# Tensor engine warm-up matmuls around the hand-over from the first expert layer to the state-space layer

A Trainium2 kernel in raw Bass, reviewed for correctness before it was run.

## The reference

~~~python
import numpy as np
import jax
import jax.numpy as jnp
def _softmax(x, axis=-1):
    return jax.nn.softmax(x, axis=axis)
def _gelu(x):
    return jax.nn.gelu(x, approximate=True)
def _silu(x):
    return jax.nn.silu(x)
def _sigmoid(x):
    return jax.nn.sigmoid(x)
def _layernorm(x, axis=-1, eps=1e-05):
    m = jnp.mean(x, axis=axis, keepdims=True)
    v = jnp.var(x, axis=axis, keepdims=True)
    return (x - m) / jnp.sqrt(v + eps)
def _scatter_add(tgt, idx, src, axis=0):
    return tgt.at[idx].add(src)
def _segment_sum(src, seg, n):
    return jax.ops.segment_sum(src, seg, n)
kernel_name = 'mk_macaron_d1_jaxref_r8_5de910'
def setup_inputs(seed: int=0):
    np.random.seed(seed)
    _w = jnp.asarray
    def _L0_attn_setup():
        import jax, jax.numpy as jnp
        import numpy as np
        BATCH, SEQ, D_MODEL, STATE_DIM = (8, 256, 128, 128)
        def _cayley_circulant_eigenvalues(a_params, n):
            half_n = n // 2
            a_full = jnp.zeros((n,), dtype=a_params.dtype)
            a_full = a_full.at[1:half_n].set(a_params[:half_n - 1])
            a_full = a_full.at[half_n + 1:].set(-a_params[:half_n - 1][::-1])
            omega = jnp.fft.fft(a_full).imag
            w2 = omega * omega
            denom = 1.0 + w2
            return ((1.0 - w2) / denom + 1j * (-2.0 * omega / denom)).astype(jnp.complex64)
        key = jax.random.key(seed)
        k1, k2, k3, k4 = jax.random.split(key, 4)
        u = jax.random.normal(k1, (BATCH, SEQ, D_MODEL), dtype=jnp.float32)
        a_params = jax.random.normal(k2, (STATE_DIM // 2,), dtype=jnp.float32) * 0.1
        B_w = jax.random.normal(k3, (STATE_DIM, D_MODEL), dtype=jnp.float32) / np.sqrt(D_MODEL).astype(np.float32)
        C_w = jax.random.normal(k4, (D_MODEL, STATE_DIM), dtype=jnp.float32) / np.sqrt(STATE_DIM).astype(np.float32)
        D = jnp.zeros((D_MODEL,), dtype=jnp.float32)
        return {'u': u, 'a_params': a_params, 'B_w': B_w, 'C_w': C_w, 'D': D}
    _L0_attn_in = _L0_attn_setup()
    def _L0_ffn_setup():
        import jax, jax.numpy as jnp
        import numpy as np
        B, S, D = (4, 256, 128)
        E = 8
        F = 512
        T = B * S
        CAP = 160
        key = jax.random.key(seed)
        k1, k2, k3, k4 = jax.random.split(key, 4)
        inputs = jax.random.normal(k1, (B, S, D), dtype=jnp.float32)
        gate_w = jax.random.normal(k2, (D, E), dtype=jnp.float32) / np.sqrt(D)
        w1 = jax.random.normal(k3, (E, D, F), dtype=jnp.float32) / np.sqrt(D)
        w2 = jax.random.normal(k4, (E, F, D), dtype=jnp.float32) / np.sqrt(F)
        return {'inputs': inputs, 'gate_w': gate_w, 'w1': w1, 'w2': w2}
    _L0_ffn_in = _L0_ffn_setup()
    _d = {'L0_attn_u': _L0_attn_in['u'], 'L0_attn_a_params': _L0_attn_in['a_params'], 'L0_attn_B_w': _L0_attn_in['B_w'], 'L0_attn_C_w': _L0_attn_in['C_w'], 'L0_attn_D': _L0_attn_in['D'], 'L0_ffn_gate_w': _L0_ffn_in['gate_w'], 'L0_ffn_w1': _L0_ffn_in['w1'], 'L0_ffn_w2': _L0_ffn_in['w2']}
    _x0 = _d['L0_attn_u']
    _d['L0_attn_u'] = jax.random.normal(jax.random.fold_in(jax.random.key(seed), 1), (8, 512, 128), dtype=_x0.dtype)
    del _x0
    return _d
def reference(L0_attn_u, L0_attn_a_params, L0_attn_B_w, L0_attn_C_w, L0_attn_D, L0_ffn_gate_w, L0_ffn_w1, L0_ffn_w2):
    def _L0_attn_ref(u, a_params, B_w, C_w, D):
        import jax, jax.numpy as jnp
        import numpy as np
        BATCH, SEQ, D_MODEL, STATE_DIM = (8, 256, 128, 128)
        def _cayley_circulant_eigenvalues(a_params, n):
            half_n = n // 2
            a_full = jnp.zeros((n,), dtype=a_params.dtype)
            a_full = a_full.at[1:half_n].set(a_params[:half_n - 1])
            a_full = a_full.at[half_n + 1:].set(-a_params[:half_n - 1][::-1])
            omega = jnp.fft.fft(a_full).imag
            w2 = omega * omega
            denom = 1.0 + w2
            return ((1.0 - w2) / denom + 1j * (-2.0 * omega / denom)).astype(jnp.complex64)
        n = B_w.shape[0]
        lambdas = _cayley_circulant_eigenvalues(a_params, n)
        Bu = jnp.einsum('bsd,nd->bsn', u, B_w)
        def step(h, bu_t):
            Wh = jnp.fft.ifft(lambdas * jnp.fft.fft(h.astype(jnp.float32))).real.astype(h.dtype)
            h_new = Wh + bu_t
            return (h_new, h_new)
        h0 = jnp.zeros((u.shape[0], n), dtype=u.dtype)
        _, hs = jax.lax.scan(step, h0, jnp.swapaxes(Bu, 0, 1))
        y = jnp.einsum('sbn,dn->bsd', hs, C_w) + D * u
        return y
    def _L0_ffn_ref(inputs, gate_w, w1, w2):
        import jax, jax.numpy as jnp
        import numpy as np
        B, S, D = (4, 256, 128)
        E = 8
        F = 512
        T = B * S
        CAP = 160
        tokens = inputs.reshape(-1, D)
        logits = tokens @ gate_w
        probs = jax.nn.softmax(logits, axis=-1)
        expert_idx = jnp.argmax(probs, axis=-1)
        mask1 = jax.nn.one_hot(expert_idx, E, dtype=tokens.dtype)
        pos = (jnp.cumsum(mask1, axis=0) - 1.0).astype(jnp.int32)
        sec_mask = mask1[:, :, None] * jax.nn.one_hot(pos, CAP, dtype=tokens.dtype)
        combine_weights = probs[:, :, None] * sec_mask
        expert_input = jnp.einsum('tec,td->ecd', sec_mask, tokens)
        h = jax.nn.relu(jnp.einsum('ecd,edf->ecf', expert_input, w1))
        expert_output = jnp.einsum('ecf,efd->ecd', h, w2)
        out = jnp.einsum('tec,ecd->td', combine_weights, expert_output)
        return out.reshape(inputs.shape)
    x = L0_attn_u
    x = x + 0.5 * _L0_ffn_ref(_layernorm(x, axis=-1), L0_ffn_gate_w, L0_ffn_w1, L0_ffn_w2)
    x = x + _L0_attn_ref(_layernorm(x, axis=-1), L0_attn_a_params, L0_attn_B_w, L0_attn_C_w, L0_attn_D)
    x = x + 0.5 * _L0_ffn_ref(_layernorm(x, axis=-1), L0_ffn_gate_w, L0_ffn_w1, L0_ffn_w2)
    return x
_drawn_inputs = setup_inputs
def setup_inputs(seed=0):
    import zlib
    import numpy as np
    out = dict(_drawn_inputs(seed))
    spreads = {'L0_attn_D': (0.0, 0.8)}
    factors = {}
    for name, (base, spread) in spreads.items():
        noise = np.random.default_rng([zlib.crc32(name.encode()), seed]).standard_normal(out[name].shape)
        drawn = base * np.exp(spread * noise) if base else spread * noise
        out[name] = jnp.asarray(drawn.astype(out[name].dtype))
    for name, factor in factors.items():
        out[name] = (out[name] * factor).astype(out[name].dtype)
    return out
~~~

## The kernel before

This version passed the check below.

Parts that the change does not touch are left out, as marked.

~~~python
import concourse.bass as bass
from concourse import mybir
from contextlib import ExitStack
def macaron_moe_ssm_kernel(nc, x_in, x_turned, a_params, b_w, c_w_turned, d_skip, gate_w, w1, w2, const_center, const_early, const_late, out):
    F32, F16, BF16, I16, I32, U32 = (mybir.dt.float32, mybir.dt.float16, mybir.dt.bfloat16, mybir.dt.int16,
                                     mybir.dt.int32, mybir.dt.uint32)
    ALU, ACT, AX = mybir.AluOpType, mybir.ActivationFunctionType, mybir.AxisListType.X
    NB, SEQ, D = x_in.shape
    E, _, F = w1.shape
    P = 128
    T = NB * SEQ
    TB = SEQ // P
    NT = T // P
    CAP = 160
    SLOTS = E * CAP
    NS = SLOTS // P
    FC = F // P
    HC = FC // 2
    Q = 32
    SW = 64
    NSTRIP = SLOTS // SW
    PIECES = [[(0, NB)], [(0, 3), (3, 6), (6, NB)]]
    TURNED = [(0, 4), (4, NB - 1)]
    HALF = NT // 2
    WARM_START, WARM_SLOTS, WARM_SSM = 5, 9, 8
    SKIP = 2.0 * T
    EPS = 1e-5
    ctx = ExitStack()
    with ctx:
        def sb(name, shape, dt=F32):
            return ctx.enter_context(nc.sbuf_tensor(name, shape, dt))
        def sem(name):
            return ctx.enter_context(nc.semaphore(name))
        bank = [ctx.enter_context(nc.psum_tensor(f"bank{i}", [P, 512], F32)) for i in range(8)]
        center = sb("center", [P, P])
        ce = sb("ce", [P, const_early.shape[1]])
        cl = sb("cl", [P, const_late.shape[1]])
        at = [0]
        def part(n):
            at[0] += n
            return ce[:, at[0] - n:at[0]]
        ident, sines = part(P), part(P)
        tri_less_one, rev, iota_place, iota_strip, token_code = part(P), part(E), part(SW), part(NSTRIP), part(NT)
        basis_in, basis_out, basis_turned = cl[:, 0:2 * P], cl[:, 2 * P:3 * P], cl[:, 3 * P:4 * P]
        tri_bf = sb("tri_bf", [P, P], BF16)
        rev_bf = sb("rev_bf", [P, E], BF16)
        token_half = sb("token_half", [P, NT], F16)
        strip_no = sb("strip_no", [P, NSTRIP, NT], I16)
        place_no = sb("place_no", [P, SW, NT], I16)
        warm_in = sb("warm_in", [P, SEQ], BF16)
        ones_bf = sb("ones_bf", [P, P], BF16)
        restart = [[sb(f"restart{n}_{k}", [P, E, (b1 - b0) * TB], BF16) for k, (b0, b1) in enumerate(PIECES[n])]
                   for n in range(2)]
        eps = sb("eps", [P, 1])
        par = sb("par", [P // 2, 1])
        bw = sb("bw", [P, D])
        cwT = sb("cwT", [P, D])
        dsk = sb("dsk", [P, D])
        gate = sb("gate", [P, E])
        gate_c = sb("gate_c", [P, Q])
        w1s = sb("w1s", [P, E, F])
        w2s = sb("w2s", [P, E, FC, D])
        xt = sb("xt", [P, T])
        x1 = sb("x1", [P, NT, D])
        x2 = sb("x2", [P, NT, D])
        xT = sb("xT", [P, 2, SEQ])
        lgT = sb("lgT", [P, 2, SEQ])
        top = sb("top", [P, NT])
        is_top = sb("is_top", [P, NT, E], BF16)
        key = sb("key", [P, NT, E], BF16)
        top_key = sb("top_key", [P, NT])
        chosen = [[sb(f"chosen{n}_{k}", [P, E, (b1 - b0) * TB], BF16) for k, (b0, b1) in enumerate(PIECES[n])]
                  for n in range(2)]
        counted = [[sb(f"counted{n}_{k}", [P, E, (b1 - b0) * TB], BF16) for k, (b0, b1) in enumerate(PIECES[n])]
                   for n in range(2)]
        own_count = sb("own_count", [P, E, NT])
        count = sb("count", [P, NT])
        over = sb("over", [P, NT])
        slot_f = sb("slot_f", [P, NT])
        slot_i = sb("slot_i", [P, NT], I16)
        split_i = sb("split_i", [P, 2, NT], I16)
        hot_place = sb("hot_place", [P, SW, NT], F16)
        hot_strip = sb("hot_strip", [P, NSTRIP, NT], F16)
        hot_tok = sb("hot_tok", [P, NSTRIP, NT], F16)
        unfilled = sb("unfilled", [SW, NSTRIP])
        below = sb("below", [SW, NSTRIP])
        tok_low = sb("tok_low", [SW, NSTRIP])
        tok_high = sb("tok_high", [SW, NSTRIP])
        tok = sb("tok", [P, NS], U32)
        xg = sb("xg", [P, NS, D])
        xc = sb("xc", [P, NS, D])
        xcT = sb("xcT", [P, SLOTS])
        gstat = sb("gstat", [P, NS, 6])
        gmv = sb("gmv", [P, NS, 2])
        gsd = sb("gsd", [P, NS])
        table_load = sb("table_load", [P, 2])
        grs = sb("grs", [P, NS])
        lg = sb("lg", [P, NS, E])
        lgx = sb("lgx", [P, NS])
        pe_ = sb("prob_e", [P, NS, E])
        psm = sb("prob_sum", [P, NS])
        prc = sb("prob_rc", [P, NS])
        gscale = sb("gscale", [P, NS])
        hT = sb("hT", [P, 2, FC, CAP])
        eoT = sb("eoT", [P, SLOTS])
        xnew = sb("xnew", [P, NS, D])
        om = sb("om", [P, 4])
        ct = sb("ct", [P, SEQ + 1])
        st = sb("st", [P, SEQ + 1])
        tmp = sb("tmp", [P, 2, SEQ // 2])
        bt = sb("bt", [P, 2 * P])
        g1 = sb("g1", [P, D])
        g2 = sb("g2", [P, D])
        sstat = sb("sstat", [P, 2, TB, 6])
        smv = sb("smv", [P, 2, TB, 2])
        ssd = sb("ssd", [P, 2, TB])
        srs = sb("srs", [P, 2, TB])
        snb = sb("snb", [P, 2, TB])
        u = sb("u", [P, 2, TB, D])
        ud = sb("ud", [P, TB, D])
        w = sb("w", [P, 2, TB, D])
        uT = sb("uT", [P, 2, SEQ])
        vq = sb("vq", [P, SEQ])
        va = sb("va", [P, SEQ])
        vb = sb("vb", [P, SEQ])
        z = sb("z", [P, SEQ])
        zc = sb("zc", [P, 2, SEQ])
        zs = sb("zs", [P, 2, SEQ])
        x1_dram = nc.dram_tensor("x1_scratch", [T, D], F32, kind="Internal").ap()
        x_rows = x_in.rearrange("b s d -> (b s) d")
        out_rows = out.rearrange("b s d -> (b s) d")
        def tiles(rows, b):
            return rows[b * SEQ:(b + 1) * SEQ, :].rearrange("(c p) d -> p c d", p=P)
        warm_set, eps_set, place_set, d_center = sem("warm_set"), sem("eps_set"), sem("place_set"), sem("d_center")
        d_early, d_late, d_gate, d_par, d_bw, d_cw, d_dsk = (sem(f"d_{n}") for n in
                                                             ("early", "late", "gate", "par", "bw", "cw", "dsk"))
        d_w1 = [sem(f"d_w1_{i}") for i in range(2)]
        d_w2 = [sem(f"d_w2_{i}") for i in range(2)]
        d_xt = [sem(f"d_xt{b}") for b in range(NB)]
        d_x1 = [sem(f"d_x1_{b}") for b in range(NB)]
        d_fill = sem("d_fill")
        d_gather = [sem(f"d_gather{j}") for j in range(NS)]
        d_scatter = sem("d_scatter")
        d_out = sem("d_out")
        pool_set, pool_chain, dve_chain = sem("pool_set"), sem("pool_chain"), sem("dve_chain")
        set_ps, set_sb = sem("set_ps"), sem("set_sb")
        gate_ps, gate_sb, omega_ps, tables = sem("gate_ps"), sem("gate_sb"), sem("omega_ps"), sem("tables")
        xT_ps, xT_sb, logits = sem("xT_ps"), sem("xT_sb"), sem("logits")
        lgT_ps, lgT_sb = sem("lgT_ps"), sem("lgT_sb")
        def piece(n, k):
            return n * len(PIECES[0]) + k
        def hot_parts(n, k):
            t0, t1 = (b * TB for b in PIECES[n][k])
            return [(t0, (t0 + t1) // 2), ((t0 + t1) // 2, t1)] if n == 0 else [(t0, t1)]
        marked, ranked, rank_read, hot, placed, indexed = (sem(n) for n in ("marked", "ranked", "rank_read", "hot",
                                                                            "placed", "indexed"))
        centered, slotT_ps, slotT_sb, slot_logits = (sem(n) for n in ("centered", "slotT_ps", "slotT_sb", "slot_logits"))
        gvar, gsd_r, lg_r, pe_r = (sem(n) for n in ("gvar", "gsd_r", "lg_r", "pe_r"))
        h_ps, h_sb, eo_ps, eo_sb, row_ps, row_sb = (sem(n) for n in ("h_ps", "h_sb", "eo_ps", "eo_sb", "row_ps", "row_sb"))
        svar, ssd_r, snb_r, u_r, ud_r, w_r = (sem(n) for n in ("svar", "ssd_r", "snb_r", "u_r", "ud_r", "w_r"))
        uT_ps, uT_sb, v_ps, vq_sb, va_r, vb_r, z_r = (sem(n) for n in ("uT_ps", "uT_sb", "v_ps", "vq_sb", "va_r", "vb_r", "z_r"))
        zc_r, zs_r, y_ps, x2_r = (sem(n) for n in ("zc_r", "zs_r", "y_ps", "x2_r"))
        def experts_before(j):
            return -(-(j + 1) * P // CAP)
        def tiles_before(e):
            return -(-(e + 1) * CAP // P)
        pe_steps = [(s[0], int(s[1])) for s in
                    "i0 x1 i1 x2 u0 i2 u1 i3 d0 i4 l0 l1 i5 d1 l2 i6 u2 l3 i7 i8 d2 i9 u3 l4 l5 l6 l7 l8 l9 u4 d3 o0 o1 u5 d4".split()]
        dve_steps = [(s[0], int(s[1])) for s in "i0 i1 i2 i3 i4 i5 d0 i6 i7 d1 i8 i9 d2 p7 l0 f0 d3".split()]
        pe_steps += [(s[0], int(s[1])) for s in "o2 o3 u6 d5 o4 o5 u7 d6 o6 o7 d7 o8 o9".split()]
        dve_steps += [(s[0], int(s[1])) for s in "o0 o1 d4 o2 p8 o3 d5 o4 o5 d6 o6 o7 d7 o8 o9".split()]
        act_steps = [(s[0], int(s[1])) for s in
                     "i0 i1 u0 i2 u1 i3 i4 i5 i6 u2 i7 i8 g0 i9 u3 u4 e0 u5 u6 u7".split()]
        block = ctx.enter_context(nc.Block())
        @block.sync
        def _(sp):
            sp.dma_start(center[:, :], const_center).then_inc(d_center, 16)
            for b in range(NB):
                sp.dma_start(xt[:, b * SEQ:(b + 1) * SEQ], x_turned[:, b * SEQ:(b + 1) * SEQ]).then_inc(d_xt[b], 16)
            sp.dma_start(bw[:, :], b_w).then_inc(d_bw, 16)
            sp.dma_start(cwT[:, :], c_w_turned).then_inc(d_cw, 16)
            sp.dma_start(cl[:, :], const_late).then_inc(d_late, 16)
            for i in range(2):
                h = slice(i * E // 2, (i + 1) * E // 2)
                sp.dma_start(w1s[:, h, :], w1[h].rearrange("e d f -> d e f")).then_inc(d_w1[i], 16)
                for e in range(i * E // 2, (i + 1) * E // 2):
                    sp.dma_start(w2s[:, e, :, :], w2[e].rearrange("(c p) d -> p c d", p=P)).then_inc(d_w2[i], 16)
            sp.dma_start(dsk[:, :], d_skip.partition_broadcast(P)).then_inc(d_dsk, 16)
            sp.wait_ge(d_gather[NS - 1], 16)
            sp.dma_start(x1_dram, x_rows).then_inc(d_fill, 16)
            sp.wait_ge(d_fill, 16)
            sp.wait_ge(d_scatter, 16 * NS)
            for b in range(NB):
                sp.dma_start(x1[:, b * TB:(b + 1) * TB, :], tiles(x1_dram, b)).then_inc(d_x1[b], 16)
            for b in range(NB):
                sp.wait_ge(x2_r, b + 1)
                sp.dma_start(tiles(out_rows, b), x2[:, b * TB:(b + 1) * TB, :]).then_inc(d_out, 16)
            sp.wait_ge(d_out, 16 * NB)
            sp.wait_ge(d_scatter, 16 * NS * 2)
        @block.gpsimd
        def _(pool):
            links = [0]
            def link(ins):
                links[0] += 1
                ins.then_inc(pool_chain, 1)
                pool.wait_ge(pool_chain, links[0])
            nc.gpsimd.memset(ones_bf[:, :], 1.0)
            nc.gpsimd.memset(warm_in[:, :], 1.0).then_inc(warm_set, 1)
            nc.gpsimd.memset(eps[:, :], EPS).then_inc(eps_set, 1)
            for n in range(2):
                for mask in restart[n]:
                    link(nc.gpsimd.memset(mask[:, :, :], 1.0))
                    nc.gpsimd.memset(mask[:, :, 0:1], 0.0)
            pool.wait_ge(d_early, 16)
            nc.gpsimd.tensor_copy(rev_bf[:, :], rev)
            nc.gpsimd.tensor_copy(tri_bf[:, :], tri_less_one).then_inc(pool_set, 1)
            nc.gpsimd.tensor_copy(strip_no[:, :, :], iota_strip.unsqueeze(2).broadcast_to([P, NSTRIP, NT]))
            nc.gpsimd.tensor_copy(token_half[:, :], token_code).then_inc(pool_set, 1)
            nc.gpsimd.memset(xg[:, :, :], 0.0).then_inc(pool_set, 1)
            def gather(n):
                pool.wait_ge(indexed, n + 1)
                pool.wait_ge(pool_set, 3)
                if n == 1:
                    pool.wait_ge(d_out, 16 * NB)
                    pool.wait_ge(row_sb, NS)
# ... lines 226 to 356 left out
        def _(dve):
# ... lines 358 to 362 left out
            V = nc.vector
# ... lines 364 to 526 left out
                dve.wait_ge(ssd_r, b + 1)
                if b >= 2:
                    dve.wait_ge(u_r, b - 1)
                link(V.reciprocal(srs[:, b % 2, :], ssd[:, b % 2, :]))
                V.scalar_tensor_tensor(snb[:, b % 2, :], smv[:, b % 2, :, 0], -1.0, srs[:, b % 2, :],
                                       ALU.mult, ALU.mult).then_inc(snb_r, 1)
            def add_back(b):
                dve.wait_ge(y_ps, b + 1)
                dve.wait_ge(w_r, b + 1)
                V.tensor_tensor(x2[:, b * TB:(b + 1) * TB, :], bank[6][:, :].rearrange("p (c d) -> p c d", c=TB),
                                w[:, b % 2, :, :], ALU.add).then_inc(x2_r, 1)
            for i in range(-2, NB + 1):
                if 0 <= i < NB:
                    dve.wait_ge(v_ps, i + 1)
                    V.tensor_tensor(va[:, :], bank[4][:, :], ct[:, 0:SEQ], ALU.mult).then_inc(va_r, 1)
                if i + 2 < NB:
                    stats(i + 2)
                if i >= 1:
                    add_back(i - 1)
                if i + 2 < NB:
                    shift(i + 2)
                if 0 <= i < NB:
                    dve.wait_ge(va_r, i + 1)
                    dve.wait_ge(vb_r, i + 1)
                    if i >= 1:
                        dve.wait_ge(zs_r, i)
                    V.tensor_tensor_scan(z[:, :], va[:, :], vb[:, :], 0.0, ALU.add, ALU.add).then_inc(z_r, 1)
                    dve.wait_ge(z_r, i + 1)
                    if i >= 2:
                        dve.wait_ge(y_ps, i - 1)
                    V.tensor_tensor(zc[:, i % 2, :], z[:, :], ct[:, 0:SEQ], ALU.mult).then_inc(zc_r, 1)
                for k, (_, b1) in enumerate(PIECES[1][:-1]):
                    if i == b1 + 1:
                        mark(1, k)
                    if i == b1 + 2:
                        make_hot(1, k)
            mark(1, len(PIECES[1]) - 1)
            make_hot(1, len(PIECES[1]) - 1)
            index(1)
            slots(1)
        @block.tensor
        def _(pe):
            M = nc.tensor.matmul
            def keep_warm(n):
                for _ in range(n):
                    M(bank[4][:, :], ones_bf[:, :], warm_in[:, :], start=True, stop=True)
            pe.wait_ge(warm_set, 1)
            keep_warm(WARM_START)
            pe.wait_ge(d_center, 16)
            pe.wait_ge(d_gate, 16)
            M(bank[5][:, 0:E], center[:, :], gate[:, :], start=True, stop=True).then_inc(gate_ps, 1)
            keep_warm(1)
            pe.wait_ge(gate_sb, 1)
            def omega():
                pe.wait_ge(d_early, 16)
                pe.wait_ge(d_par, 16)
                M(bank[5][:, E:E + 1], sines[0:P // 2, :], par[:, :], start=True, stop=True).then_inc(omega_ps, 1)
            def turn_x2(b):
                pe.wait_ge(x2_r, b + 1)
                if b >= 1:
                    pe.wait_ge(xT_sb, b)
                for c in range(TB):
                    ins = nc.tensor.transpose(bank[1][:, c * P:(c + 1) * P], x2[:, b * TB + c, :], ident)
                ins.then_inc(xT_ps, 1)
            def gate_turned(k):
                for j, b in enumerate(range(*TURNED[k])):
                    pe.wait_ge(d_xt[b], 16)
                    ins = M(bank[2 + k][j * Q:(j + 1) * Q, :], gate_c[:, :], xt[:, b * SEQ:(b + 1) * SEQ],
                            start=True, stop=True)
                    if b + 1 < TURNED[k][1]:
                        keep_warm(2)
                ins.then_inc(lgT_ps, 1)
                keep_warm(2)
            def turn_logits(k):
                rows = (TURNED[k][1] - TURNED[k][0]) * Q
                pe.wait_ge(lgT_sb, k + 1)
                for c in range(TB):
                    ins = nc.tensor.transpose(bank[2 + k][:, c * rows:(c + 1) * rows],
                                              lgT[0:rows, k, c * P:(c + 1) * P], ident[0:rows, 0:rows])
                ins.then_inc(logits, 1)
            def gate_last():
                pe.wait_ge(d_xt[NB - 1], 16)
                for c in range(TB):
                    t = (NB - 1) * TB + c
                    ins = M(bank[1][:, c * E:(c + 1) * E], xt[:, t * P:(t + 1) * P], gate_c[:, 0:E],
                            start=True, stop=True)
                ins.then_inc(logits, 1)
            def gate_x2(b):
                k = [b0 <= b < b1 for b0, b1 in PIECES[1]].index(True)
                pe.wait_ge(xT_sb, b + 1)
                if k >= 2 and b == PIECES[1][k][0]:
                    pe.wait_ge(rank_read, piece(1, k - 2) + 1)
                for c in range(TB):
                    t = (b - PIECES[1][k][0]) * TB + c
                    ins = M(bank[2 + k % 2][:, t * E:(t + 1) * E], xT[:, b % 2, c * P:(c + 1) * P], gate_c[:, 0:E],
                            start=True, stop=True)
                ins.then_inc(logits, 1)
            def rank(n, k):
                wd = (PIECES[n][k][1] - PIECES[n][k][0]) * TB
                pe.wait_ge(marked, piece(n, k) + 1)
                q = bank[2 + k % 2][:, 0:wd * E].rearrange("p (e t) -> p e t", e=E)
                for before in range(k):
                    last = (PIECES[n][before][1] - PIECES[n][before][0]) * TB - 1
                    M(q, ones_bf[:, :], counted[n][before][:, :, last:last + 1].broadcast_to([P, E, wd]),
                      start=(before == 0), stop=False)
                M(q, ones_bf[:, :], counted[n][k][:, :, :], start=(k == 0), stop=False)
                M(q, tri_bf[:, :], chosen[n][k][:, :, :], start=False, stop=True).then_inc(ranked, 1)
            def place(n, k):
                for part_no, (t0, t1) in enumerate(hot_parts(n, k)):
                    pe.wait_ge(hot, sum(len(hot_parts(m, j)) for m, j in ((0, 0), (1, 0), (1, 1), (1, 2)) if (m, j) < (n, k))
                               + part_no + 1)
                    for t in range(t0, t1):
                        ins = M(bank[7][0:SW, 0:NSTRIP], hot_place[:, :, t], hot_tok[:, :, t],
                                start=(t == 0), stop=(t == NT - 1))
                if k == len(PIECES[n]) - 1:
                    ins.then_inc(placed, 1)
            def slots(n):
                for kind, i in pe_steps:
                    if kind == "x":
                        keep_warm(i)
                    elif kind == "i":
                        pe.wait_ge(centered, n * NS + i + 1)
                        if i >= 2:
                            pe.wait_ge(slotT_sb, n * NS + i - 1)
                        nc.tensor.transpose(bank[i % 2][:, 0:P], xc[:, i, :], ident)\
                            .then_inc(slotT_ps, 1)
                    elif kind == "l":
                        pe.wait_ge(slotT_sb, n * NS + i + 1)
                        pe.wait_ge(indexed, n + 1)
                        ins = M(bank[2][:, i * E:(i + 1) * E], xcT[:, i * P:(i + 1) * P], gate[:, :], start=True, stop=True)
                        if i == NS - 1:
                            ins.then_inc(slot_logits, 1)
                    elif kind == "u":
                        if n == 0 and i % (E // 2) == 0:
                            pe.wait_ge(d_w1[i // (E // 2)], 16)
                        pe.wait_ge(slotT_sb, n * NS + tiles_before(i))
                        for half in range(2):
                            if i >= 1:
                                pe.wait_ge(h_sb, n * 2 * E + 2 * (i - 1) + half + 1)
                            for c in range(HC):
                                ch = half * HC + c
                                ins = M(bank[4 + half][:, c * CAP:(c + 1) * CAP],
                                        w1s[:, i, ch * P:(ch + 1) * P], xcT[:, i * CAP:(i + 1) * CAP],
                                        start=True, stop=True)
                            ins.then_inc(h_ps, 1)
                    elif kind == "d":
                        if n == 0 and i % (E // 2) == 0:
                            pe.wait_ge(d_w2[i // (E // 2)], 16 * (E // 2))
                        pe.wait_ge(h_sb, n * 2 * E + 2 * i + 2)
                        if i >= 2:
                            pe.wait_ge(eo_sb, n * E + i - 1)
                        for c in range(FC):
                            ins = M(bank[6 + i % 2][:, 0:CAP], w2s[:, i, c, :], hT[:, i % 2, c, :],
                                    start=(c == 0), stop=(c == FC - 1))
                        ins.then_inc(eo_ps, 1)
                    else:
                        pe.wait_ge(eo_sb, n * E + min(E, experts_before(i)))
                        if i == 0:
                            pe.wait_ge(lg_r, n + 1)
                        if i >= 2:
                            pe.wait_ge(row_sb, n * NS + i - 1)
                        nc.tensor.transpose(bank[2 + i % 2][:, 0:P], eoT[:, i * P:(i + 1) * P], ident)\
                            .then_inc(row_ps, 1)
            gate_turned(0)
            omega()
            turn_logits(0)
            gate_turned(1)
            turn_logits(1)
            gate_last()
            pe.wait_ge(d_late, 16)
            pe.wait_ge(d_bw, 16)
            pe.wait_ge(d_cw, 16)
            M(bank[6][:, 0:2 * P], bw[:, :], basis_in, start=True, stop=True)
            M(bank[4][:, 0:P], basis_out, cwT[:, :], start=True, stop=True)
            M(bank[4][:, P:2 * P], basis_turned, cwT[:, :], start=True, stop=True).then_inc(set_ps, 1)
            pe.wait_ge(pool_set, 1)
            rank(0, 0)
            pe.wait_ge(tables, 1)
            keep_warm(16)
            place(0, 0)
            keep_warm(24)
            slots(0)
            def turn_u(b):
                pe.wait_ge(u_r, b + 1)
                if b >= 1:
                    pe.wait_ge(uT_sb, b)
                for c in range(TB):
                    ins = nc.tensor.transpose(bank[0][:, c * P:(c + 1) * P], u[:, b % 2, c, :], ident)
                ins.then_inc(uT_ps, 1)
            def read_out(b):
                pe.wait_ge(zc_r, b + 1)
                pe.wait_ge(zs_r, b + 1)
                if b >= 1:
                    pe.wait_ge(x2_r, b)
                for c in range(TB):
                    cs = slice(c * P, (c + 1) * P)
                    M(bank[6][:, cs], zc[:, b % 2, cs], g1[:, :], start=True, stop=False)
                    ins = M(bank[6][:, cs], zs[:, b % 2, cs], g2[:, :], start=False, stop=True)
                ins.then_inc(y_ps, 1)
            pe.wait_ge(row_sb, NS)
            pe.wait_ge(d_x1[0], 16)
            keep_warm(WARM_SSM)
            turn_u(0)
            for i in range(NB + 2):
                if i < NB:
                    pe.wait_ge(uT_sb, i + 1)
                    if i >= 1:
                        pe.wait_ge(va_r, i)
                        pe.wait_ge(vq_sb, i)
                    M(bank[4][:, :], bt[:, 0:P], uT[:, i % 2, :], start=True, stop=True)
                    M(bank[5][:, :], bt[:, P:2 * P], uT[:, i % 2, :], start=True, stop=True).then_inc(v_ps, 1)
                if i - 2 == NB - 2:
                    gate_x2(i - 2)
                if 0 <= i - 1 < NB:
                    read_out(i - 1)
                if i + 1 < NB:
                    turn_u(i + 1)
                for k, (_, b1) in enumerate(PIECES[1][:-1]):
                    if i == b1 + 2:
                        rank(1, k)
                    if i == b1 + 3 and b1 + 3 <= NB:
                        place(1, k)
                if 0 <= i - 2 < NB - 2 or i - 2 == NB - 1:
                    gate_x2(i - 2)
                if 0 <= i - 1 < NB:
                    turn_x2(i - 1)
            for k, (_, b1) in enumerate(PIECES[1][:-1]):
                if b1 + 3 > NB:
                    place(1, k)
            rank(1, len(PIECES[1]) - 1)
            place(1, len(PIECES[1]) - 1)
            pe.wait_ge(indexed, 2)
            keep_warm(WARM_SLOTS)
            slots(1)
def shape_constants(np, P, E, SW, NSTRIP, NT):
    n = np.arange(P)
    eye = np.eye(P)
    k = np.arange(P) % (P // 2)
    rows = np.arange(1, P + 1)
    sines = -2.0 * np.sin(2 * np.pi * ((rows[:, None] * k[None, :]) % P) / P)
    sines[P // 2 - 1:, :] = 0.0
    low = (np.arange(NT)[None, :] % (NT // 2)) * P + n[:, None] + 1.0
    token_code = np.where(np.arange(NT)[None, :] < NT // 2, low, -low)
    early = np.concatenate([
        eye, sines,
        (n[:, None] <= n[None, :]).astype(float) - 1.0,
        np.tile(E - np.arange(E), (P, 1)), np.tile(np.arange(SW), (P, 1)), np.tile(np.arange(NSTRIP), (P, 1)), token_code], axis=1)
    q = np.arange(P // 2)
    cos = np.cos(2 * np.pi * ((n[:, None] * q[None, :]) % P) / P)
    sin = np.sin(2 * np.pi * ((n[:, None] * q[None, :]) % P) / P)
    alt = (-1.0) ** n
    re_in, im_in = cos, -sin
    im_in[:, 0] = alt
    re_out, im_out = 2.0 / P * cos, -2.0 / P * sin
    re_out[:, 0], im_out[:, 0] = 1.0 / P, alt / P
    late = np.concatenate([re_in, im_in, im_in, -re_in, re_out, im_out, im_out, -re_out], axis=1)
    return (eye - 1.0 / P).astype(np.float32), early.astype(np.float32), late.astype(np.float32)
def kernel(**inputs):
    import numpy as np
    import concourse.bacc as bacc
    from concourse.bass_utils import run_bass_kernel_spmd
    ins = {n: np.ascontiguousarray(inputs[n]) for n in (
        "L0_attn_u", "L0_attn_a_params", "L0_attn_B_w", "L0_attn_C_w", "L0_attn_D", "L0_ffn_gate_w", "L0_ffn_w1", "L0_ffn_w2")}
    x = ins["L0_attn_u"]
    shape, n_experts = x.shape, ins["L0_ffn_w1"].shape[0]
    center, early, late = shape_constants(np, 128, n_experts, 64, n_experts * 160 // 64, shape[0] * shape[1] // 128)
    arrays = {
        "x": x, "x_turned": np.ascontiguousarray(x.reshape(-1, shape[2]).T), "a_params": ins["L0_attn_a_params"],
        "b_w": ins["L0_attn_B_w"], "c_w_turned": np.ascontiguousarray(ins["L0_attn_C_w"].T), "d_skip": ins["L0_attn_D"],
        "gate_w": ins["L0_ffn_gate_w"], "w1": ins["L0_ffn_w1"], "w2": ins["L0_ffn_w2"],
        "const_center": center, "const_early": early, "const_late": late}
    nc = bacc.Bacc("TRN2", target_bir_lowering=False, num_devices=1)
    args = [nc.dram_tensor(n, a.shape, mybir.dt.from_np(a.dtype), kind="ExternalInput").ap()
            for n, a in arrays.items()]
    out = nc.dram_tensor("out", shape, mybir.dt.float32, kind="ExternalOutput").ap()
    macaron_moe_ssm_kernel(nc, *args, out)
    r = run_bass_kernel_spmd(nc, [arrays], core_ids=[0])
    return r.results[0]["out"]
~~~

## The change

The change keeps the PE array's clock up across the wait for the scattered rows to come back from DRAM, so that the state-space layer starts at full rate. It issues one batch of dummy matmuls as soon as the expert rows have left PSUM and a second batch once the first sequence has landed. Two more fill the gap while the first turned tile is copied out of PSUM. `WARM_SSM` rises from 8 to 17, which at 512 columns per matmul covers about one activity window.

~~~diff
--- before.py
+++ after.py
@@ -21,9 +21,9 @@
     NSTRIP = SLOTS // SW
     PIECES = [[(0, NB)], [(0, 3), (3, 6), (6, NB)]]
     TURNED = [(0, 4), (4, NB - 1)]
     HALF = NT // 2
-    WARM_START, WARM_SLOTS, WARM_SSM = 5, 9, 8
+    WARM_START, WARM_SLOTS, WARM_SSM = 5, 9, 17
     SKIP = 2.0 * T
     EPS = 1e-5
     ctx = ExitStack()
     with ctx:
@@ -723,11 +723,13 @@
                     M(bank[6][:, cs], zc[:, b % 2, cs], g1[:, :], start=True, stop=False)
                     ins = M(bank[6][:, cs], zs[:, b % 2, cs], g2[:, :], start=False, stop=True)
                 ins.then_inc(y_ps, 1)
             pe.wait_ge(row_sb, NS)
+            keep_warm(WARM_SSM)
             pe.wait_ge(d_x1[0], 16)
             keep_warm(WARM_SSM)
             turn_u(0)
+            keep_warm(2)
             for i in range(NB + 2):
                 if i < NB:
                     pe.wait_ge(uT_sb, i + 1)
                     if i >= 1:
~~~

## The check

The check is the build for the chip, then a run in the instruction-level simulator with its race detector on. The run must end, and the outputs must be finite and agree with the reference within bounds. The ways it can end:

A. it passes
B. a data race: two accesses to the same memory (SBUF, PSUM or DRAM) that nothing orders, a PSUM bank conflict among them
C. a semaphore race: a wait that different increments can meet, or an increment or clear that is not ordered with a wait and can change what the wait sees
D. deadlock or hang: instructions wait on each other for ever, whether the build finds the cycle, the simulator stops, or the run times out
E. NaN or inf turns up in an output or on the way
F. wrong values: finite, but they differ from the reference by more than the check allows
G. a read of memory that was never written or still holds another tile's data, or an access out of bounds
H. the build refuses the kernel: no space, an operand or instruction that the hardware rules do not allow, or a check of the builder such as low-precision accumulation
I. the chip stops the program with an error

## The review, before the run

The change adds only calls of `keep_warm`, all on the tensor queue. Each call issues `M(bank[4][:, :], ones_bf[:, :], warm_in[:, :], start=True, stop=True)` with no wait and no increment. The count at this point goes from 8 to 17 + 17 + 2 = 36. The questions are who else uses bank 4, whether its data is still wanted, and whether the operands are still valid.

**Bank 4, earlier readers.** This is the riskiest part, because the first batch now stands before `pe.wait_ge(d_x1[0], 16)`.
- The last real writes to bank 4 are the first half of `u7` in `slots(0)`. The relu step drains them and counts on `h_sb`.
- Step `d7` comes later in `pe_steps` and waits `h_sb >= n * 2 * E + 2 * i + 2` = 0 + 14 + 2 = 16. That is every increment of the first expert layer (8 experts, 2 halves).
- `o8`, `o9` and `pe.wait_ge(row_sb, NS)` follow `d7`, so every relu read of bank 4 is ordered before the new matmuls.
- The old `keep_warm(WARM_SSM)` drew nothing from `d_x1[0]` for bank 4's safety. That semaphore covers `x1` in SBUF.

**Bank 4, setup data.** `set_ps` covers the products in `bank[4][:, 0:2 * P]`. The unchanged `keep_warm(16)` after `pe.wait_ge(tables, 1)`, and then all of `slots(0)`, already overwrite those columns. The new calls come later still.

**Bank 4, later readers.** In the state-space loop, DVE reads the bank in `V.tensor_tensor(va[:, :], bank[4][:, :], ct[:, 0:SEQ], ALU.mult)` after `v_ps >= i + 1`.
- `v_ps` first rises with the bank 5 matmul of trip 0. On the PE queue that follows `keep_warm(2)` and the real bank 4 matmul.
- No read can therefore fall on the dummies.
- `keep_warm(2)` stands outside `for i in range(NB + 2)` and runs once. Inside the loop it would have overwritten bank 4 ahead of the `va_r` wait; here it does not.

**Accumulation bits.** The real write to bank 4 is one matmul with `start=True`, so the dummy sums (128 in each element) are overwritten, not added. No accumulation group is open in bank 4 at any of the three places. By the Trainium skill's PSUM page, a starting matmul clears bits only in its own bank and quadrants, so banks 0, 5 and 6 keep theirs.

**Bank 0.** `turn_u(0)` writes bank 0 and raises `uT_ps`. The two dummies that follow may run while bank 0 is being copied out, but they write bank 4, a different bank. `uT_sb >= 1` still guards the use of `uT`.

**Operands.** GpSimd sets `ones_bf` and `warm_in` once, and PE waits `warm_set >= 1` at its start. The unchanged `keep_warm(WARM_SLOTS)` before `slots(1)` uses both later still, so they must already stay intact. Shapes are unchanged: 128 x 128 against 128 x 512 in BF16, filling one 2 KiB bank.

**Semaphores and hangs.** No wait, increment or threshold changes. The first batch delays PE, but nothing it waits for depends on later PE work. `d_x1[0]` needs `d_scatter >= 16 * NS`, whose rows are all in `xnew` once `row_sb` reaches `NS`, so no cycle appears.

**Timing only.** A warm 512-column matmul takes about 0.216 µs, so 17 take about 3.7 µs. Orders that rest on semaphores do not move. The waits on shared DMA counters visible here (`d_w2[i]`, `d_scatter`, `d_out`) ask for whole totals and do not depend on PE speed. Finishing later is the only plausible cost.

**Numerics.** No real operand changes, and no dummy result is read.

The place that deserves the least trust is the first batch, since it moves writes to bank 4 ahead of a wait. The ACT code and part of the DVE code are not shown. A hidden bank 4 reader would have to be one that nothing orders before `pe.wait_ge(row_sb, NS)`. `act_steps` and `dve_steps` show no such step, and in the old order such a reader would also have met the dummy writes without a visible guard.

Chances: A 96%, B 2%, C 0.3%, D 0.5%, E 0.2%, F 0.4%, G 0.2%, H 0.3%, I 0.1%.

Forecast: A

## The result

The version passed the check.

## An earlier try

An earlier version of this change failed with a semaphore race:

~~~text
SemaphoreRace: PE (I-1689) waits for semaphore $142 d_scatter >= 128, which can be met by Pool (I-164) (incremented it to 16), Pool (I-168) (incremented it to 32), Pool (I-172) (incremented it to 48), Pool (I-176) (incremented it to 64), Pool (I-180) (incremented it to 80), Pool (I-184) (incremented it to 96), Pool (I-188) (incremented it to 112), Pool (I-192) (incremented it to 128) and also by Pool (I-172) (incremented it to 48), Pool (I-176) (incremented it to 64), Pool (I-180) (incremented it to 80), Pool (I-184) (incremented it to 96), Pool (I-188) (incremented it to 112), Pool (I-192) (incremented it to 128), Pool (I-196) (incremented it to 144), Pool (I-200) (incremented it to 160): on hardware the wait may pass after either.
~~~

From that version to this one:

~~~diff
--- before.py
+++ after.py
@@ -16,19 +16,19 @@
     NS = SLOTS // P
     FC = F // P
     HC = FC // 2
     Q = 32
     SW = 64
     NSTRIP = SLOTS // SW
     PIECES = [[(0, NB)], [(0, 3), (3, 6), (6, NB)]]
     TURNED = [(0, 4), (4, NB - 1)]
     HALF = NT // 2
-    WARM_START, WARM_SLOTS, WARM_SSM = 5, 9, 26
+    WARM_START, WARM_SLOTS, WARM_SSM = 5, 9, 17
     SKIP = 2.0 * T
     EPS = 1e-5
     ctx = ExitStack()
     with ctx:
         def sb(name, shape, dt=F32):
             return ctx.enter_context(nc.sbuf_tensor(name, shape, dt))
         def sem(name):
             return ctx.enter_context(nc.semaphore(name))
         bank = [ctx.enter_context(nc.psum_tensor(f"bank{i}", [P, 512], F32)) for i in range(8)]
@@ -718,19 +718,20 @@
                 pe.wait_ge(zs_r, b + 1)
                 if b >= 1:
                     pe.wait_ge(x2_r, b)
                 for c in range(TB):
                     cs = slice(c * P, (c + 1) * P)
                     M(bank[6][:, cs], zc[:, b % 2, cs], g1[:, :], start=True, stop=False)
                     ins = M(bank[6][:, cs], zs[:, b % 2, cs], g2[:, :], start=False, stop=True)
                 ins.then_inc(y_ps, 1)
             pe.wait_ge(row_sb, NS)
-            pe.wait_ge(d_scatter, 16 * (NS - 2))
+            keep_warm(WARM_SSM)
+            pe.wait_ge(d_x1[0], 16)
             keep_warm(WARM_SSM)
             turn_u(0)
             keep_warm(2)
             for i in range(NB + 2):
                 if i < NB:
                     pe.wait_ge(uT_sb, i + 1)
                     if i >= 1:
                         pe.wait_ge(va_r, i)
                         pe.wait_ge(vq_sb, i)
~~~

## Which parts matter

Each of these was run through the same check:

- the change without its part at lines 25 to 25 (from `WARM_START, WARM_SLOTS, WARM_SSM = 5, 9, 8`) of the kernel before: passed the check
- the change without its part at lines 727 to 727 (from `pe.wait_ge(d_x1[0], 16)`) of the kernel before: passed the check
- the change without its part at lines 730 to 730 (from `for i in range(NB + 2):`) of the kernel before: passed the check

## Why

The change adds work only to the tensor queue. It issues `keep_warm` at three places: a first batch of 17 dummy matmuls, a second batch grown from 8 to 17, and two more after `turn_u(0)`. None of them has a wait or an increment, so no semaphore count moves. What had to hold is the order around bank 4, and the wait between the batches.

**The wait between the two batches.** This is where the earlier try failed. It had `pe.wait_ge(d_scatter, 16 * (NS - 2))` in place of the wait on `d_x1[0]`. `NS` is 1280 / 128 = 10, so the threshold is 128.

The first expert layer's ten scatters each add 16 to the one semaphore, for a total of 160. The tool lists two sets of eight that reach 128: I-164 to I-192, and I-172 to I-200. A partial total over a shared counter does not say which transfers have landed, and the detector reported it as a semaphore race.

The passing version keeps `pe.wait_ge(d_x1[0], 16)`. `d_x1[b]` belongs to one load, `.then_inc(d_x1[b], 16)`, so 16 can be met in one way only. That load follows `sp.wait_ge(d_scatter, 16 * NS)`, which asks for all ten. The Trainium skill's page "DMA: Bandwidth & Descriptors" gives the same ground: a shared count can be filled by another transfer's increments, and only a full increment means that data has landed.

**Bank 4 before the first batch.** The expert layer's last real writes there are the first half of `u7`. On the tensor queue `d7` follows and waits `h_sb >= 0 + 14 + 2 = 16`, which is eight experts times two halves. The `u` step waits on the same `h_sb` before it reuses `bank[4 + half]`, so that count stands for the reads being done. Then come `o8`, `o9` and `pe.wait_ge(row_sb, NS)`. A batch placed between `u7` and `d7`, with no wait of its own, could overwrite the hidden units before they were read. Not run.

**Bank 4 after the last dummies.** In the state-space loop, DVE reads bank 4 only after `v_ps >= i + 1`. `v_ps` is raised by the bank 5 matmul, which the queue issues after `keep_warm(2)` and after the real `M(bank[4][:, :], bt[:, 0:P], ...)`. That matmul has `start=True`, so it replaces the dummy sums.

Had `keep_warm(2)` stood at the head of the loop, trip 1 would have written bank 4 before `pe.wait_ge(va_r, i)`, while DVE might still be reading trip 0's result. Not run.

**Bank 0.** `turn_u(0)` writes bank 0, and the two dummies write bank 4. The copy out of bank 0 is still awaited by `pe.wait_ge(uT_sb, i + 1)`.

**Runs with a part left out.** Leaving out the new count at line 25, the first batch, or the last two each passed. The kernel without all three passed as well. So no part of the change carries correctness; each only had to do no harm.

The evidence does not settle whether any of the 36 dummies saves time. The failed try also had `WARM_SSM` at 26 and no batch before the wait, but its message names only the `d_scatter` wait. Whether it would have passed with that wait alone replaced was not run.

## On a chip

A simulator pass does not show whether the dummies keep the array's clock up. The Trainium skill's page "TensorE: Matmul & The Clock Gate" says that the activity window runs freely, so the clock's state when the real matmuls start can vary from run to run. No run on a chip is shown.

## The review in hindsight

The forecast was right. The step that decided it was counting `h_sb` at `d7`, "0 + 14 + 2 = 16", which puts all relu reads of bank 4 before the new batch. The step on `v_ps`, which puts the later DVE reads after the dummies, closed the other side. The remark that visible waits on shared DMA counters "ask for whole totals" names the property that the earlier try broke with its threshold of 128.

One argument was weaker than it looked. Of a hidden bank 4 reader it says that "in the old order such a reader would also have met the dummy writes without a visible guard". In the old order the dummies came after `d_x1[0]`, which follows all the scatters, so a reader that ran before a scatter could have been ordered by that chain. If so, moving the batch ahead of the wait would remove that order. The conclusion rests on `h_sb` and on the pass, not on this comparison.

## What to carry to other kernels

When filler work is added to a queue, find the last reader of the memory it overwrites and the semaphore count that puts this reader first. Then find the next real write and check that it starts afresh. When a wait is moved earlier in time, do not lower its threshold to a partial total on a semaphore that several DMAs increment: different transfers can meet it. Wait for the whole total of every transfer that can have incremented it by then, or for a semaphore that belongs to one transfer.
